# A change to a kernel

A Trainium2 kernel in raw Bass. Each change is traced through the code before it is run; then its result is given, and at the end why.

## The kernel

This version passes the check below. Parts that the changes do not touch are left out, as marked.

~~~python
from contextlib import ExitStack
import concourse.bass as bass
from concourse import mybir
F32 = mybir.dt.float32
BF16 = mybir.dt.bfloat16
I32 = mybir.dt.int32
ALU = mybir.AluOpType
ACT = mybir.ActivationFunctionType
AX_X = mybir.AxisListType.X
P = 128
BIG = 1.0e30
def gnn_layer(nc, x, src, dst, etype, w_q, w_k, w_v, attn_bias, out_w, out_b, gamma, beta, out):
    N, HID = x.shape
    E = src.shape[0]
    R, H, _, D = w_q.shape
    RH = R * H
    TILES = -(-N // P)
    NPAD = TILES * P
    LASTN = N - (TILES - 1) * P
    ROWS = -(-E // P)
    FULL = E // P
    TAIL = E - FULL * P
    B = 4
    STEPS = -(-(ROWS + TILES - 1) // (2 * B)) * 2 * B
    NB = STEPS // B
    NI = NB // 2
# ... lines 27 to 52 stand in the diff
        def sem(name):
# ... lines 54 to 60 stand in the diff
        ident = sb("ident", [P, P])
        ones = sb("ones", [P, P])
        step_id = sb("step_id", [P, ROWT])
# ... lines 64 to 80 left out
        tile_i = sb("tile_i", [1, RROWS], I32)
        crow = sb("crow", [1, RROWS])
        cplus = sb("cplus", [1, RROWS])
# ... lines 84 to 106 stand in the diff
        shl = flat_l[:, 0:2 * ROWT * P].rearrange("p (n k e) -> p n k e", n=2, k=ROWT)
        ints = erow[:].rearrange("p k a e -> p (k a e)")
# ... lines 109 to 112 left out
        fell = sb("fell", [P, 1])
        unsorted_i = sb("unsorted_i", [1, 1], I32)
        oh_lo, oh_lo_t, dst_rep, same, below, above = (flat_a[:, n * P:(n + 1) * P] for n in range(6))
        count, prefix, start, oh_hi, here = (flat_l[:, n * TILES:(n + 1) * TILES] for n in range(5))
# ... lines 117 to 145 stand in the diff
        s = {n: sem(n) for n in (
# ... lines 147 to 158 stand in the diff
        def upto(b):
            return b + CREDIT + 1
# ... lines 161 to 169 stand in the diff
            sp.dma_start(chk[0:CHK_P - 1, CHK_C:CHK_C + 1], dst[CHK_C:E].rearrange("(p c) -> p c", c=CHK_C)[:, 0:1],
                         allow_slow_non_contiguous=True).then_inc(s["s_chk"], 16)
# ... lines 172 to 183 left out
                    sp.sem_inc(s["sp_turn"], 1)
# ... lines 185 to 188 left out
                    sp.sem_inc(s["sp_turn"], 1)
# ... lines 190 to 195 left out
            sp.wait_ge(s["sch"], DLOC_DONE)
            sp.dma_start(dflat[:, 1:ROWT * P * P + 1].rearrange("o (k p e) -> (o p) k e", k=ROWT, e=P), erf[:, 3, :, :]).then_inc(s["s_dfl"], 16)
            sp.dma_start(dflat[:, 0:1], neg5[:, 0:1]).then_inc(s["s_dfl"], 16)
            sp.dma_start(dflat[:, ROWT * P * P + 1:ROWT * P * P + 2], neg5[:, 1:2]).then_inc(s["s_dfl"], 16)
# ... lines 200 to 205 stand in the diff
                done = s["tab_out0"] if j == 0 else s["tab_out1"]
                sp.wait_ge(s["tab_dve"], len(DVE_R) * (t + 1))
                sp.sem_inc(s["sp_turn"], 1)
                sp.wait_ge(s["tab_act"], len(ACT_R) * (t + 1))
                sp.sem_inc(s["sp_turn"], 1)
# ... lines 211 to 218 left out
                    sp.sem_inc(s["sp_turn"], 1)
# ... lines 220 to 223 left out
            for t in range(TILES - 3, TILES):
# ... lines 225 to 230 stand in the diff
            sp.wait_ge(s["s_out"], 32)
        @block.gpsimd
        def _(pool):
# ... lines 234 to 236 left out
            nc.gpsimd.memset(neg5[:], -5.0e5).then_inc(s["s_pad"], 1)
# ... lines 238 to 243 stand in the diff
            nc.gpsimd.affine_select(out=ident[:], in_=ident[:], compare_op=ALU.not_equal, fill=1.0, base=0,
# ... lines 245 to 267 left out
            with pool.Fori(0, NI) as i:
                for j in range(2):
# ... lines 270 to 272 left out
                    done = s["kq0"] if j == 0 else s["kq1"]
# ... lines 274 to 276 left out
            with pool.Fori(0, NB // 4) as i:
                for q in range(4):
                    pool.wait_ge(s["vist_ready"], upto(4 * i + q))
                    pool.sem_inc(s["pool_turn"], 1)
                    for k in range(B):
                        nc.gpsimd.indirect_dma_start(vg[:, q, k, :], None, v_tab,
# ... lines 283 to 289 stand in the diff
                    act.dma_start(kst[:, j, r, HID:KW], attn_bias[r:r + 1, :].broadcast_to((P, H))).then_inc(s["s_bias"], 16)
            for n, w in ((0, w_k), (1, w_v), (2, w_q)):
                for r in range(R):
                    act.dma_start(w_all[:, r, n, :].rearrange("k (h d) -> k h d", h=H), w[r].rearrange("h k d -> k h d")).then_inc(s["s_w"], 16)
# ... lines 294 to 312 left out
            act.wait_ge(s["edges_rdy"], 1)
            def stage_indices(b, j):
                nc.scalar.copy(ist[:, j, 0, :], kidx[:, bass.ds(B * b, B)])
# ... lines 316 to 354 stand in the diff
            for q in range(2):
                stage_value_indices(q, q)
            with act.Fori(0, NB // 4) as i:
                for q in range(4):
                    b = 4 * i + q
                    act.wait_ge(s["wv_ready"], upto(b - 2))
                    act.sem_inc(s["act_turn"], 1)
# ... lines 362 to 368 stand in the diff
                    act.wait_ge(s["o_mm"], t - 1)
                nc.scalar.copy(agt[:, t % 2, :], bank[t % 2][:, 0:P]).then_inc(s["o_cp"], 1)
# ... lines 371 to 374 left out
        def _(pe):
            mm = nc.tensor.matmul
            for name in ("mlt_ready", "fb_ready", "tmax_mm", "c_ohtp", "c_ex", "c_den", "d_ohtp", "d_ex", "v_mm"):
                pe.sem_inc(s[name], CREDIT)
# ... lines 379 to 385 stand in the diff
            pe.wait_ge(s["s_const"], 4)
            pe.wait_ge(s["chk_done"], 2)
            mm(bank[0][0:1, 0:1], fell[0:CHK_P, :], ones[0:CHK_P, 0:1], start=True, stop=True).then_inc(s["fell_ps"], 1)
# ... lines 389 to 392 left out
                    pe.sem_inc(s["pe_turn"], 1)
# ... lines 394 to 400 left out
                    pe.sem_inc(s["pe_turn"], 1)
# ... lines 402 to 405 left out
                    pe.sem_inc(s["pe_turn"], 1)
                    mm(bank[2][:, 0:TILES], oh_lo_t, start, start=True, stop=True).then_inc(s["sort_rk"], 1)
            pe.wait_ge(s["sch"], CPLUS_DONE)
            mm(bank[0][:, 0:RROWS], ones[0:1, :], cplus[:], start=True, stop=True).then_inc(s["sch_ps"], 1)
            pe.wait_ge(s["sch"], ADDR_DONE)
            for n in range(2):
# ... lines 412 to 418 stand in the diff
                    pe.wait_ge(s["sch"], SHIFT_DONE)
                if n >= 2:
                    pe.wait_ge(s["tr_sb"], n - 1)
                for k in range(ROWT):
                    last = nc.tensor.transpose(bank[3 + n % 2][:, k * P:(k + 1) * P], erf[:, n, k, :], ident[:])
# ... lines 424 to 442 left out
            with pe.Fori(1, TILES // 2) as i:
                for j in range(2):
# ... lines 445 to 525 stand in the diff
                pe.sem_inc(s["pe_turn"], 1)
                for k in range(B):
                    last = mm(agg_ps[:, bass.ds(at[k], HID)], oh[:, q, k, :], prod[:, q % 2, k, :],
# ... lines 529 to 545 left out
            for t in range(TILES):
                if t >= 2:
                    pe.wait_ge(s["o_cp"], t - 1)
                nc.tensor.transpose(bank[t % 2][:, 0:P], agg[:, t, :], ident[:]).then_inc(s["o_tr"], 1)
                if t >= 1:
                    project(t - 1)
            project(TILES - 1)
# ... lines 553 to 559 stand in the diff
                    self.sem, self.n, self.base = s[name], 0, base
                def link(self, ins):
                    self.n += 1
                    ins.then_inc(self.sem, 1)
                    dve.wait_ge(self.sem, self.base + self.n)
# ... lines 565 to 628 left out
            sch = Chain("sch")
# ... lines 630 to 638 left out
                V.tensor_scalar(less[:, k, :], bank[0][:, 0:RROWS], step_id[:, k:k + 1], None, ALU.is_lt).then_inc(s["dve_turn"], 1)
# ... lines 640 to 642 left out
            sch.link(V.tensor_copy(row_i[:], row_f[:]))
            assert sch.n == ROWI_DONE
# ... lines 645 to 658 stand in the diff
            sch.link(V.tensor_tensor(erf[:, 0, :, :], erf[:, 0, :, :], esf[:, :, 2, :], ALU.add))
            sch.link(V.tensor_scalar(erf[:, 1, :, :], esf[:, :, 1, :], float(R), None, ALU.mult))
            sch.link(V.tensor_tensor(erf[:, 1, :, :], erf[:, 1, :, :], esf[:, :, 2, :], ALU.add))
            sch.link(V.tensor_copy(erf[:, 2, :, :], esf[:, :, 2, :]))
# ... lines 663 to 676 stand in the diff
            V.tensor_scalar(tpen[:], tmask[:], 1.0, BIG, ALU.subtract, ALU.mult).then_inc(s["edges_rdy"], 1)
            dve.wait_ge(s["s_wot"], 1)
            V.tensor_copy(wo_t[:], bank[7][:, 0:P]).then_inc(s["dve_turn"], 1)
            V.memset(fwd[:, 1, B * P - 1:B * P], -BIG).then_inc(s["dve_turn"], 1)
            V.memset(x_n[:, TILES - 1, :], 0.0).then_inc(s["dve_turn"], 1)
            dve.wait_ge(s["s_bias"], 32 * R)
            def table_tile(t, j, free):
                if free is not None:
                    dve.wait_ge(*free)
                for r in DVE_R:
# ... lines 687 to 689 left out
                    V.tensor_scalar(qst[:, j, r, :], bank[r][:, 2 * HID:3 * HID], SCALE, None, ALU.mult).then_inc(s["tab_dve"], 1)
            for t in range(2):
                table_tile(t, t, None)
            with dve.Fori(1, TILES // 2) as i:
# ... lines 694 to 700 stand in the diff
                last.then_inc(done, 1)
# ... lines 702 to 773 stand in the diff
                dve.wait_ge(s["v_mm"], upto(b - 2))
                dve.wait_ge(s[f"v{slot}"], landed)
# ... lines 776 to 834 left out
~~~

## The check

Each version is built for the chip and then run in the instruction-level simulator with its race detector on. The run must end, and the outputs must be finite and agree with the reference within bounds. A version can fail by a data race, a semaphore race, a deadlock, NaN or inf, wrong values, a read of memory that it has not written, or a refusal by the build. The simulator fills memory that was never written with NaN and refuses most reads of bytes that still belong to an earlier tile.

## Change 1, to the kernel above

~~~diff
--- before.py
+++ after.py
@@ -27,26 +27,29 @@
     ROWT = -(-STEPS // P)
     RROWS = ROWS + 1
     KW = HID + H
-    PERB = 12
-    TBANKS = -(-TILES // PERB)
+    LAG = 24
+    SPAN = B * (LAG - 2) - (B - 1)
+    WIN = B * RH
     SCALE = 1.0 / (D ** 0.5)
     DVE_R = list(range(0, R, 2))
     ACT_R = list(range(1, R, 2))
     CPLUS_DONE = 3
     ROWI_DONE = CPLUS_DONE + 5
-    ADDR_DONE = ROWI_DONE + 4 + 2 * (TBANKS - 1)
+    ADDR_DONE = ROWI_DONE + 4
     DLOC_DONE = ADDR_DONE + 7
     SHIFT_DONE = DLOC_DONE + 3
     CHK_P = max(p for p in range(1, P + 1) if E % p == 0)
     CHK_C = E // CHK_P
     assert CHK_C + 10 <= ROWT * 3 * P
-    assert HID == P and H * D == P and 0 < TAIL < P and B * P == 512 and PERB * RH <= 512
+    assert HID == P and H * D == P and 0 < TAIL < P and B * P == 512
+    assert LAG % 2 == 0 and SPAN + 1 < STEPS
     rec = nc.dram_tensor("edge_rows", [RROWS, 3 * P], I32).ap()
     srt = nc.dram_tensor("sorted_edge_rows", [ROWS, 3 * P], I32).ap()
     k_tab = nc.dram_tensor("k_table", [NPAD * R, KW], F32).ap()
     v_tab = nc.dram_tensor("v_table", [NPAD * R, HID], F32).ap()
     q_tab = nc.dram_tensor("q_table", [NPAD * R, HID], F32).ap()
     dflat = nc.dram_tensor("local_dst", [1, ROWT * P * P + 2], F32).ap()
+    pen_rows = nc.dram_tensor("run_penalty", [1, ROWT * P * P], F32).ap()
     with ExitStack() as ctx:
         def sb(name, shape, dt=F32):
             return ctx.enter_context(nc.sbuf_tensor(name, shape, dt))
@@ -54,7 +57,8 @@
             return ctx.enter_context(nc.semaphore(name))
         psum = ctx.enter_context(nc.psum_tensor("psum", [P, 8 * 512], F32))
         bank = [psum[:, 512 * n:512 * (n + 1)] for n in range(8)]
-        node_ps = psum[:, 5 * 512:8 * 512]
+        ml_ps, back_ps, win_t = (bank[0], bank[1]), bank[2], bank[3][:, 0:WIN]
+        turn_ps, exp_ps, win_d = (bank[4], bank[5]), bank[6], bank[7][:, 0:WIN]
         agg_ps = psum[:, 0:TILES * HID]
         iota_n = sb("iota_n", [P, P])
         iota_i = sb("iota_i", [P, P], I32)
@@ -84,23 +88,26 @@
         row_f = sb("row_f", [P, ROWT])
         row_i = sb("row_i", [P, ROWT], I32)
         tile_f = sb("tile_f", [P, ROWT])
-        ge1 = sb("ge1", [P, ROWT])
-        ge2 = sb("ge2", [P, ROWT])
         addr2 = sb("addr2", [P, ROWT, 2])
         addr_row = sb("addr_row", [1, 2, ROWT * P], I32)
+        rel_row = sb("rel_row", [1, STEPS], I32)
+        acc_row = sb("acc_row", [1, NB + 1], I32)
+        spans = sb("spans", [1, STEPS - SPAN - 1])
+        long_i = sb("long_i", [1, 2], I32)
+        zeros = sb("zeros", [1, WIN], BF16)
         erow = sb("erow", [P, ROWT, 3, P], I32)
         kidx = sb("kidx", [P, ROWT * P])
         qidx = sb("qidx", [P, ROWT * P])
         ety = sb("ety", [P, ROWT * P])
         dloc = sb("dloc", [P, ROWT * P])
-        pen = sb("pen", [P, ROWT * P])
         islast = sb("islast", [P, ROWT * P])
         tmask = sb("tmask", [P, STEPS, R])
         tpen = sb("tpen", [P, STEPS, R])
         logit = sb("logit", [P, STEPS, H])
         prob = sb("prob", [P, STEPS, H])
-        attn = sb("attn", [P, STEPS, H])
-        flat_l, flat_p, flat_a = (t[:].rearrange("p s h -> p (s h)") for t in (logit, prob, attn))
+        work = sb("work", [P, 2 * B * (KW + HID) + 2 * B * HID + 4 * B * P])
+        flat_l, flat_p = (t[:].rearrange("p s h -> p (s h)") for t in (logit, prob))
+        flat_a = work[:]
         erf = flat_p[:, 0:6 * ROWT * P].rearrange("p (n k e) -> p n k e", n=6, k=ROWT)
         esf = flat_a[:, 0:3 * ROWT * P].rearrange("p (k n e) -> p k n e", k=ROWT, n=3)
         less = flat_a[:, 3 * ROWT * P:3 * ROWT * P + ROWT * RROWS].rearrange("p (k c) -> p k c", k=ROWT)
@@ -117,29 +124,31 @@
         dst_f, lo_f, hi_f, before, rank, spot_f = (flat_l[:, 5 * TILES + n:5 * TILES + n + 1] for n in range(6))
         lo_i, hi_i, rank_i = (ints[:, CHK_C + 7 + n:CHK_C + 8 + n] for n in range(3))
         ist = sb("ist", [P, 2, 2, B], I32)
-        pst = sb("pst", [P, 2, B])
-        ring = sb("ring", [P, 2 * B * (KW + HID)])
+        ring = work[:, 0:2 * B * (KW + HID)]
         kg = ring[:, 0:2 * B * KW].rearrange("p (j b c) -> p j b c", j=2, b=B)
         qg = ring[:, 2 * B * KW:].rearrange("p (j b c) -> p j b c", j=2, b=B)
         vg = ring[:, 0:4 * B * HID].rearrange("p (j b c) -> p j b c", j=4, b=B)
-        prod = sb("prod", [P, 2, B, HID])
+        prod = work[:, 2 * B * (KW + HID):2 * B * (KW + 2 * HID)].rearrange("p (j b c) -> p j b c", j=2, b=B)
         lsum = sb("lsum", [P, 2, B, H])
         ml = sb("ml", [P, 2, B, R, H])
-        oh = sb("oh", [P, 4, B, P])
-        oht = sb("oht", [P, 2, B, P], BF16)
+        oh = work[:, 2 * B * (KW + 2 * HID):].rearrange("p (j b n) -> p j b n", j=4, b=B)
+        oht = sb("oht", [P, 2, B, P])
+        oht_v = sb("oht_v", [P, 2, B, P], BF16)
         pen_s = sb("pen_s", [RH, 2, B * P])
         fwd = sb("fwd", [RH, 2, B * P])
         fe = sb("fe", [P, 2, B, RH])
-        sel = sb("sel", [P, 2, B * R, 3 * H])
+        sel3 = sb("sel3", [P, 2, B * R, 3 * H])
+        sel = sb("sel", [P, 2, B * R, H])
         tsel = sb("tsel", [P, 2, B, H])
         zed = sb("zed", [P, 2, B, H])
         pm = sb("pm", [P, 2, B, R, H])
         att = sb("att", [P, 2, B, H])
-        node_f = sb("node_f", [P, TBANKS * 512])
-        node3 = sb("node3", [P, TBANKS * 512 // H, 3, H], BF16)
+        node_max = sb("node_max", [P, (TILES + B - 1) * RH])
+        node_sum = sb("node_sum", [P, (TILES + B - 1) * RH])
+        node3 = sb("node3", [P, TILES * R, 3, H], BF16)
         agg = logit[:].rearrange("p s h -> p (s h)")[:, 0:TILES * HID].rearrange("p (t c) -> p t c", t=TILES)
         hh = prob[:].rearrange("p s h -> p (s h)")[:, 0:TILES * HID].rearrange("p (t c) -> p t c", t=TILES)
-        sq = attn[:].rearrange("p s h -> p (s h)")[:, 0:TILES * HID].rearrange("p (t c) -> p t c", t=TILES)
+        sq = work[:, 0:TILES * HID].rearrange("p (t c) -> p t c", t=TILES)
         agt = sb("agt", [P, 2, P])
         mu = sb("mu", [P, TILES])
         var = sb("var", [P, TILES])
@@ -147,12 +156,12 @@
             "s_x s_xs0 s_xs1 s_w s_wo s_vecs s_bias s_pad s_ip s_rec s_lastd s_const s_id s_wot "
             "s_chk chk_done fell_ps flag_rdy in_order sort_mask sort_in sort_dve sort_oh sort_zero sort_cnt sort_add sort_base sort_start "
             "sort_t sort_tc sort_rk sort_spot sort_out sort_placed sort_back "
-            "sch sch_ps s_erow s_dfl s_shl addr_ps addr_rdy tr_ps tr_sb edges_rdy zero_rdy "
+            "sch sch_ps s_erow s_dfl s_shl s_prow pen0 pen1 addr_ps addr_rdy tr_ps tr_sb edges_rdy zero_rdy "
             "xt_ps xt_sb tab_mm tab_dve tab_act tab_out0 tab_out1 "
-            "ist_ready pst_ready kq0 kq1 logit_done ml_ready oh_ready mlt_ready pens_ready f_ready fb_ready fe_ready tmax_mm "
-            "nmax_rdy dve_b dve_c dve_d dve_v dve_t "
+            "ist_ready kq0 kq1 logit_done ml_ready oh_ready mlt_ready f_ready fb_ready fe_ready tmax_mm "
+            "long_rdy t_acc d_acc win_zero dve_b dve_c dve_d dve_v dve_t "
             "c_oh c_ohtp c_oht c_ex c_sel c_z c_p c_pm c_den "
-            "nden_rdy zero2 split1 split2 attn_done d_oh d_ohtp d_oht d_ex d_sel "
+            "nden_rdy split d_oh d_ohtp d_oht d_ex d_sel "
             "vist_ready v0 v1 v2 v3 wv_ready v_mm agg_rdy "
             "o_tr o_cp o_mm o_ev fin s_out sq_ask sq_got pool_turn act_turn sp_turn pe_turn dve_turn").split()}
         CREDIT = 4
@@ -161,9 +170,14 @@
         x_full = x[0:(TILES - 1) * P, :].rearrange("(t p) d -> p t d", p=P)
         out_full = out[0:(TILES - 1) * P, :].rearrange("(t p) d -> p t d", p=P)
         block = ctx.enter_context(nc.Block())
-        def addr_of(pe, which, step):
-            return pe.value_load(addr_row[0:1, which, bass.ds(step, 1)], min_val=0,
-                                 max_val=(TILES - 1) * P if which else (TBANKS - 1) * 512 + PERB * RH)
+        def pairs(engine, first, end, batch):
+            with engine.Fori(first // 2, end // 2) as i:
+                for j in range(2):
+                    batch(2 * i + j, j)
+        def short_of(engine):
+            return engine.value_load(long_i[0:1, 1:2], min_val=0, max_val=1)
+        def long_of(engine):
+            return engine.value_load(long_i[0:1, 0:1], min_val=0, max_val=1)
         @block.sync
         def _(sp):
             sp.dma_start(chk[:, 0:CHK_C], dst.rearrange("(p c) -> p c", p=CHK_P)).then_inc(s["s_chk"], 16)
@@ -200,6 +214,8 @@
             sp.wait_ge(s["s_dfl"], 48)
             sp.dma_start(shl[:, 0, :, :], dflat[:, 0:ROWT * P * P].rearrange("o (k p e) -> (o p) k e", k=ROWT, e=P)).then_inc(s["s_shl"], 16)
             sp.dma_start(shl[:, 1, :, :], dflat[:, 2:ROWT * P * P + 2].rearrange("o (k p e) -> (o p) k e", k=ROWT, e=P)).then_inc(s["s_shl"], 16)
+            sp.wait_ge(s["sch"], SHIFT_DONE)
+            sp.dma_start(pen_rows.rearrange("o (k p e) -> (o p) k e", k=ROWT, e=P), erf[:, 5, :, :]).then_inc(s["s_prow"], 16)
             def load_tile(t, j):
                 sp.dma_start(xs[:, j, :], x[bass.ds(t * P, P), :]).then_inc(s["s_xs0"] if j == 0 else s["s_xs1"], 16)
             def store_tile(t, j):
@@ -225,6 +241,16 @@
                 store_tile(t, t % 2)
             sp.dma_start(x_n[:, 0:TILES - 1, :], x_full).then_inc(s["s_x"], 16)
             sp.dma_start(x_n[0:LASTN, TILES - 1, :], x[(TILES - 1) * P:N, :]).then_inc(s["s_x"], 16)
+            def load_penalty(b, j):
+                sp.dma_start(pen_s[:, j, :], pen_rows[:, bass.ds(B * P * b, B * P)].broadcast_to((RH, B * P))).then_inc(s["pen0"] if j == 0 else s["pen1"], 16)
+            sp.wait_ge(s["s_prow"], 16)
+            load_penalty(0, 0)
+            load_penalty(1, 1)
+            with sp.Fori(0, NI - 1) as i:
+                for j in range(2):
+                    sp.wait_ge(s["f_ready"], upto(2 * i + j))
+                    sp.sem_inc(s["sp_turn"], 1)
+                    load_penalty(2 * i + j + 2, j)
             sp.wait_ge(s["fin"], 1)
             sp.dma_start(out_full, sq[:, 0:TILES - 1, :]).then_inc(s["s_out"], 16)
             sp.dma_start(out[(TILES - 1) * P:N, :], sq[0:LASTN, TILES - 1, :]).then_inc(s["s_out"], 16)
@@ -238,6 +264,7 @@
             nc.gpsimd.iota(iota_i[:], [[1, P]], base=0, channel_multiplier=0).then_inc(s["s_const"], 1)
             nc.gpsimd.iota(crow_i[:], [[1, RROWS]], base=0, channel_multiplier=0).then_inc(s["s_const"], 1)
             nc.gpsimd.iota(step_i[:], [[P, ROWT]], base=0, channel_multiplier=1).then_inc(s["s_const"], 1)
+            nc.gpsimd.memset(zeros[:], 0.0)
             nc.gpsimd.memset(ones[:], 1.0).then_inc(s["s_const"], 1)
             nc.gpsimd.memset(ident[:], 0.0).then_inc(s["s_id"], 1)
             pool.wait_ge(s["s_id"], 1)
@@ -283,7 +310,7 @@
                                                      bass.IndirectOffsetOnAxis(ap=ist[:, q // 2, q % 2, k:k + 1], axis=0)).then_inc(s[f"v{q}"], 16)
         @block.scalar
         def _(act):
-            for name in ("ist_ready", "pst_ready", "pens_ready", "fe_ready", "c_oht", "c_p", "d_oht", "vist_ready"):
+            for name in ("ist_ready", "fe_ready", "c_oht", "c_p", "d_oht", "vist_ready"):
                 act.sem_inc(s[name], CREDIT)
             for j in range(2):
                 for r in range(R):
@@ -316,39 +343,48 @@
                 nc.scalar.copy(ist[:, j, 1, :], qidx[:, bass.ds(B * b, B)]).then_inc(s["ist_ready"], 1)
             stage_indices(0, 0)
             stage_indices(1, 1)
-            with act.Fori(0, NI) as i:
-                for j in range(2):
-                    b = 2 * i + j
-                    act.wait_ge(s["logit_done"], upto(b))
-                    act.sem_inc(s["act_turn"], 1)
-                    stage_indices(b + 2, j)
-                    act.wait_ge(s["mlt_ready"], upto(b - 2))
-                    act.sem_inc(s["act_turn"], 1)
-                    nc.scalar.copy(pst[:, j, :], pen[:, bass.ds(B * b, B)]).then_inc(s["pst_ready"], 1)
-                    act.wait_ge(s["mlt_ready"], upto(b))
-                    nc.scalar.copy(pen_s[:, j, :], bank[2 + j][0:RH, :]).then_inc(s["pens_ready"], 1)
-                    act.wait_ge(s["tmax_mm"], upto(b - 2))
-                    act.wait_ge(s["fb_ready"], upto(b))
-                    act.sem_inc(s["act_turn"], 1)
-                    for k in range(B):
-                        last = nc.scalar.activation(fe[:, j, k, :], bank[4][:, (j * B + k) * RH:(j * B + k + 1) * RH], ACT.Copy,
-                                                    scale=islast[:, bass.ds(B * b + k, 1)])
-                    last.then_inc(s["fe_ready"], 1)
-            def one_hot_back(b, j, ready, done, used):
-                act.wait_ge(used, upto(b - 2))
-                act.wait_ge(ready, upto(b))
-                nc.scalar.copy(oht[:, j, :, :].rearrange("p b n -> p (b n)"), bank[j]).then_inc(done, 1)
+            def logits_batch(b, j):
+                act.wait_ge(s["logit_done"], upto(b))
+                act.sem_inc(s["act_turn"], 1)
+                stage_indices(b + 2, j)
+            def last_edges(b, j):
+                act.wait_ge(s["tmax_mm"], upto(b - 2))
+                act.wait_ge(s["fb_ready"], upto(b))
+                act.sem_inc(s["act_turn"], 1)
+                for k in range(B):
+                    last = nc.scalar.activation(fe[:, j, k, :], back_ps[:, (j * B + k) * RH:(j * B + k + 1) * RH], ACT.Copy,
+                                                scale=islast[:, bass.ds(B * b + k, 1)])
+                last.then_inc(s["fe_ready"], 1)
+            def one_hot_back(b, j):
+                act.wait_ge(s["c_ex"], upto(b - 2))
+                act.wait_ge(s["c_ohtp"], upto(b))
+                nc.scalar.copy(oht[:, j, :, :].rearrange("p b n -> p (b n)"), turn_ps[j]).then_inc(s["c_oht"], 1)
             def exponential(b, j):
                 act.wait_ge(s["c_z"], upto(b))
                 act.sem_inc(s["act_turn"], 1)
                 nc.scalar.activation(prob[:, bass.ds(B * b, B), :], zed[:, j, :, :], ACT.Exp).then_inc(s["c_p"], 1)
-            one_hot_back(0, 0, s["c_ohtp"], s["c_oht"], s["c_ex"])
-            with act.Fori(0, NI - 1) as i:
-                for j in range(2):
-                    one_hot_back(2 * i + j + 1, 1 - j, s["c_ohtp"], s["c_oht"], s["c_ex"])
-                    exponential(2 * i + j, j)
-            one_hot_back(NB - 1, 1, s["c_ohtp"], s["c_oht"], s["c_ex"])
-            exponential(NB - 2, 0)
+            def both_batches(b, j):
+                logits_batch(b, j)
+                exponential(b - LAG, j)
+                last_edges(b, j)
+                one_hot_back(b - LAG + 1, 1 - j)
+            def logits_only(b, j):
+                logits_batch(b, j)
+                last_edges(b, j)
+            def softmax_only(b, j):
+                one_hot_back(b + 1, 1 - j)
+                exponential(b, j)
+            pairs(act, 0, LAG, logits_only)
+            act.wait_ge(s["long_rdy"], 1)
+            with act.If(short_of(act) > 0):
+                one_hot_back(0, 0)
+                pairs(act, LAG, NB, both_batches)
+            with act.If(long_of(act) > 0):
+                pairs(act, LAG, NB, logits_only)
+                one_hot_back(0, 0)
+                pairs(act, 0, NB - LAG, softmax_only)
+            pairs(act, NB - LAG, NB - 2, softmax_only)
+            softmax_only(NB - 2, 0)
             exponential(NB - 1, 1)
             def stage_value_indices(b, q):
                 nc.scalar.copy(ist[:, q // 2, q % 2, :], kidx[:, bass.ds(B * b, B)]).then_inc(s["vist_ready"], 1)
@@ -362,7 +398,7 @@
                     stage_value_indices(b + 2, (q + 2) % 4)
                     act.wait_ge(s["d_ex"], upto(b - 2))
                     act.wait_ge(s["d_ohtp"], upto(b))
-                    nc.scalar.copy(oht[:, q % 2, :, :].rearrange("p b n -> p (b n)"), bank[7]).then_inc(s["d_oht"], 1)
+                    nc.scalar.copy(oht_v[:, q % 2, :, :].rearrange("p b n -> p (b n)"), bank[7]).then_inc(s["d_oht"], 1)
             for t in range(TILES):
                 act.wait_ge(s["o_tr"], t + 1)
                 if t >= 2:
@@ -379,7 +415,11 @@
             def addrs_of(which, b):
                 return nc.values_load_multi_w_load_instructions(
                     addr_row[0:1, which, bass.ds(B * b, B)], engines=[mybir.EngineType.PE], min_val=0,
-                    max_val=(TILES - 1) * P if which else TBANKS * 512 - RH, skip_runtime_bounds_check_because="tiles are clamped to TILES - 1 when the schedule is made")[1]
+                    max_val=(TILES - 1) * (P if which else RH), skip_runtime_bounds_check_because="tiles are clamped to TILES - 1 when the schedule is made")[1]
+            def window_addrs_of(b):
+                return nc.values_load_multi_w_load_instructions(
+                    rel_row[0:1, bass.ds(B * b, B)], engines=[mybir.EngineType.PE], min_val=0, max_val=WIN - RH,
+                    skip_runtime_bounds_check_because="a step is at most one node tile on from the step before")[1]
             pe.wait_ge(s["s_id"], 2)
             pe.wait_ge(s["s_wo"], 16)
             nc.tensor.transpose(bank[7][:, 0:P], wo_raw[:], ident[:]).then_inc(s["s_wot"], 1)
@@ -412,7 +452,7 @@
                 for k in range(ROWT):
                     last = mm(bank[1 + n][0:1, k * P:(k + 1) * P], addr2[:, k, n:n + 1], ident[:], start=True, stop=True)
             last.then_inc(s["addr_ps"], 1)
-            for n in range(6):
+            for n in range(5):
                 if n == 0:
                     pe.wait_ge(s["sch"], DLOC_DONE)
                 if n == 4:
@@ -445,81 +485,97 @@
                     table_tile(2 * i + j, j, 16 * i + 16, False)
             table_tile(TILES - 1, 0, 16 * (TILES // 2 + 1), False)
             pe.wait_ge(s["zero_rdy"], 1)
-            with pe.Fori(0, NI) as i:
-                for j in range(2):
-                    b = 2 * i + j
-                    at = addrs_of(0, b)
-                    pe.wait_ge(s["pst_ready"], upto(b))
-                    pe.wait_ge(s["f_ready"], upto(b - 2))
-                    pe.wait_ge(s["ml_ready"], upto(b))
-                    pe.sem_inc(s["pe_turn"], 1)
-                    for k in range(B):
-                        nc.tensor.transpose(bank[j][0:RH, k * P:(k + 1) * P], ml[:, j, k, :, :].rearrange("p r h -> p (r h)"), ident[:])
-                    for k in range(B):
-                        last = nc.tensor.transpose(bank[2 + j][0:RH, k * P:(k + 1) * P], pst[:, j, k:k + 1].broadcast_to((P, RH)), ident[:])
-                    last.then_inc(s["mlt_ready"], 1)
-                    pe.wait_ge(s["fe_ready"], upto(b - 2))
-                    pe.wait_ge(s["f_ready"], upto(b))
-                    pe.sem_inc(s["pe_turn"], 1)
-                    for k in range(B):
-                        last = nc.tensor.transpose(bank[4][:, (j * B + k) * RH:(j * B + k + 1) * RH], fwd[:, j, k * P:(k + 1) * P], ident[0:RH, 0:RH])
-                    last.then_inc(s["fb_ready"], 1)
-                    pe.wait_ge(s["oh_ready"], upto(b))
-                    pe.wait_ge(s["fe_ready"], upto(b))
-                    pe.sem_inc(s["pe_turn"], 1)
-                    for k in range(B):
-                        last = mm(node_ps[:, bass.ds(at[k], RH)], oh[:, j, k, :], fe[:, j, k, :],
-                                  start=False, stop=True, skip_group_check=True)
-                    last.then_inc(s["tmax_mm"], 1)
-            def turn(b, out_bank, j4, made, turned):
-                pe.wait_ge(made, upto(b))
-                for k in range(B):
-                    last = nc.tensor.transpose(out_bank[:, k * P:(k + 1) * P], oh[:, j4, k, :], ident[:])
-                last.then_inc(turned, 1)
-            def expand(b, out_bank, j, back, expanded):
-                at = addrs_of(0, b)
-                pe.wait_ge(back, upto(b))
+            def masked_logits(b, j):
+                pe.wait_ge(s["f_ready"], upto(b - 2))
+                pe.wait_ge(s["ml_ready"], upto(b))
                 pe.sem_inc(s["pe_turn"], 1)
                 for k in range(B):
-                    last = mm(out_bank[:, 3 * k * RH:3 * (k + 1) * RH], oht[:, j, k, :],
-                              node3[:].rearrange("p g n h -> p (g n h)")[:, bass.ds(at[k] * 3, 3 * RH)], start=True, stop=True)
-                last.then_inc(expanded, 1)
-            def add_up(b, j, j4):
-                at = addrs_of(0, b)
+                    last = nc.tensor.transpose(ml_ps[j][0:RH, k * P:(k + 1) * P], ml[:, j, k, :, :].rearrange("p r h -> p (r h)"), ident[:])
+                last.then_inc(s["mlt_ready"], 1)
+            def maxima_back(b, j):
+                pe.wait_ge(s["fe_ready"], upto(b - 2))
+                pe.wait_ge(s["f_ready"], upto(b))
+                pe.sem_inc(s["pe_turn"], 1)
+                for k in range(B):
+                    last = nc.tensor.transpose(back_ps[:, (j * B + k) * RH:(j * B + k + 1) * RH], fwd[:, j, k * P:(k + 1) * P], ident[0:RH, 0:RH])
+                last.then_inc(s["fb_ready"], 1)
+            def to_nodes(window, at, one_hot, values, done):
+                mm(window, zeros[0:1, 0:P], zeros[0:1, :], start=True, stop=True)
+                for k in range(B):
+                    last = mm(window[:, bass.ds(at[k], RH)], one_hot[:, k, :], values[:, k, :],
+                              start=False, stop=True, skip_group_check=True)
+                last.then_inc(done, 1)
+            def maxima_to_nodes(b, j):
+                at = window_addrs_of(b)
+                pe.wait_ge(s["oh_ready"], upto(b))
+                pe.wait_ge(s["t_acc"], upto(b))
+                pe.wait_ge(s["fe_ready"], upto(b))
+                pe.sem_inc(s["pe_turn"], 1)
+                to_nodes(win_t, at, oh[:, j, :, :], fe[:, j, :, :], s["tmax_mm"])
+            def sums_to_nodes(b, j):
+                at = window_addrs_of(b)
+                pe.wait_ge(s["d_acc"], upto(b))
                 pe.wait_ge(s["c_pm"], upto(b))
                 pe.sem_inc(s["pe_turn"], 1)
+                to_nodes(win_d, at, oh[:, 2 + j, :, :], pm[:, j, :, :, :].rearrange("p b r h -> p b (r h)"), s["c_den"])
+            def turn_c(b, j):
+                pe.wait_ge(s["c_oht"], upto(b - 2))
+                pe.wait_ge(s["c_oh"], upto(b))
                 for k in range(B):
-                    last = mm(node_ps[:, bass.ds(at[k], RH)], oh[:, j4, k, :],
-                              pm[:, j, k, :, :].rearrange("p r h -> p (r h)"), start=False, stop=True, skip_group_check=True)
-                last.then_inc(s["c_den"], 1)
-            pe.wait_ge(s["nmax_rdy"], 1)
-            def turn_c(b, q):
-                pe.wait_ge(s["c_oht"], upto(b - 2))
-                turn(b, bank[q % 2], q % 4, s["c_oh"], s["c_ohtp"])
-            def expand_c(b, q):
-                pe.wait_ge(s["c_sel"], upto(b - 2))
-                expand(b, bank[2 + q % 2], q % 2, s["c_oht"], s["c_ex"])
-            turn_c(0, 0)
-            expand_c(0, 0)
-            turn_c(1, 1)
-            expand_c(1, 1)
-            with pe.Fori(0, NB // 4 - 1) as i:
-                for q in range(4):
-                    b = 4 * i + q + 1
-                    turn_c(b + 1, q + 2)
-                    add_up(b - 1, q % 2, q)
-                    expand_c(b + 1, q + 2)
-            for b in range(NB - 3, NB - 1):
-                turn_c(b + 1, b + 1)
-                add_up(b - 1, (b - 1) % 2, (b - 1) % 4)
-                expand_c(b + 1, b + 1)
-            add_up(NB - 2, 0, 2)
-            add_up(NB - 1, 1, 3)
+                    last = nc.tensor.transpose(turn_ps[j][:, k * P:(k + 1) * P], oh[:, 2 + j, k, :], ident[:])
+                last.then_inc(s["c_ohtp"], 1)
+            def expand_c(b, j, maxima):
+                at = addrs_of(0, b)
+                pe.wait_ge(s["c_sel"], upto(b - 1))
+                pe.wait_ge(s["c_oht"], upto(b))
+                pe.wait_ge(s["t_acc"], upto(maxima + 1))
+                pe.sem_inc(s["pe_turn"], 1)
+                for k in range(B):
+                    last = mm(exp_ps[:, k * RH:(k + 1) * RH], oht[:, j, k, :], node_max[:, bass.ds(at[k], RH)], start=True, stop=True)
+                last.then_inc(s["c_ex"], 1)
+            def both_batches(b, j):
+                masked_logits(b, j)
+                maxima_back(b, j)
+                sums_to_nodes(b - LAG, j)
+                maxima_to_nodes(b, j)
+                turn_c(b - LAG + 1, 1 - j)
+                expand_c(b - LAG + 1, 1 - j, b - 1)
+            def logits_only(b, j):
+                masked_logits(b, j)
+                maxima_back(b, j)
+                maxima_to_nodes(b, j)
+            def softmax_only(b, j):
+                turn_c(b + 1, 1 - j)
+                expand_c(b + 1, 1 - j, NB - 1)
+                sums_to_nodes(b, j)
+            pairs(pe, 0, LAG, logits_only)
+            pe.wait_ge(s["long_rdy"], 1)
+            with pe.If(short_of(pe) > 0):
+                turn_c(0, 0)
+                expand_c(0, 0, LAG - 2)
+                pairs(pe, LAG, NB, both_batches)
+            with pe.If(long_of(pe) > 0):
+                pairs(pe, LAG, NB, logits_only)
+                turn_c(0, 0)
+                expand_c(0, 0, NB - 1)
+                pairs(pe, 0, NB - LAG, softmax_only)
+            pairs(pe, NB - LAG, NB - 2, softmax_only)
+            softmax_only(NB - 2, 0)
+            sums_to_nodes(NB - 1, 1)
             pe.wait_ge(s["nden_rdy"], 1)
             def turn_and_expand_d(b, q):
                 pe.wait_ge(s["d_sel"], upto(b - 1))
-                turn(b, bank[7], q, s["d_oh"], s["d_ohtp"])
-                expand(b, bank[7], q % 2, s["d_oht"], s["d_ex"])
+                pe.wait_ge(s["d_oh"], upto(b))
+                for k in range(B):
+                    last = nc.tensor.transpose(bank[7][:, k * P:(k + 1) * P], oh[:, q, k, :], ident[:])
+                last.then_inc(s["d_ohtp"], 1)
+                at = addrs_of(0, b)
+                pe.wait_ge(s["d_oht"], upto(b))
+                pe.sem_inc(s["pe_turn"], 1)
+                for k in range(B):
+                    last = mm(bank[7][:, 3 * k * RH:3 * (k + 1) * RH], oht_v[:, q % 2, k, :],
+                              node3[:].rearrange("p g n h -> p (g n h)")[:, bass.ds(at[k] * 3, 3 * RH)], start=True, stop=True)
+                last.then_inc(s["d_ex"], 1)
             def aggregate(b, q):
                 at = addrs_of(1, b)
                 pe.wait_ge(s["wv_ready"], upto(b))
@@ -553,7 +609,7 @@
         @block.vector
         def _(dve):
             V = nc.vector
-            for name in ("logit_done", "ml_ready", "oh_ready", "f_ready", "c_oh", "c_sel", "c_z", "c_pm", "d_oh", "d_sel", "wv_ready"):
+            for name in ("logit_done", "ml_ready", "oh_ready", "f_ready", "t_acc", "d_acc", "c_oh", "c_sel", "c_z", "c_pm", "d_oh", "d_sel", "wv_ready"):
                 dve.sem_inc(s[name], CREDIT)
             class Chain:
                 def __init__(self, name, base=0):
@@ -645,14 +701,22 @@
             sch.link(V.tensor_tensor(tile_f[:], step_id[:], row_f[:], ALU.subtract))
             sch.link(V.tensor_scalar(tile_f[:], tile_f[:], float(TILES - 1), None, ALU.min))
             sch.link(V.tensor_scalar(addr2[:, :, 0], tile_f[:], float(RH), None, ALU.mult))
-            for m in range(1, TBANKS):
-                sch.link(V.tensor_scalar(ge1[:], tile_f[:], float(PERB * m), float(512 - PERB * RH), ALU.is_ge, ALU.mult))
-                sch.link(V.tensor_tensor(addr2[:, :, 0], addr2[:, :, 0], ge1[:], ALU.add))
             sch.link(V.tensor_scalar(addr2[:, :, 1], tile_f[:], float(P), None, ALU.mult))
             assert sch.n == ADDR_DONE
             dve.wait_ge(s["addr_ps"], 1)
             V.tensor_copy(addr_row[:, 0, :], bank[1][0:1, :]).then_inc(s["addr_rdy"], 1)
             V.tensor_copy(addr_row[:, 1, :], bank[2][0:1, :]).then_inc(s["addr_rdy"], 1)
+            dve.wait_ge(s["addr_rdy"], 2)
+            by_batch = addr_row[:, 0, 0:STEPS].rearrange("o (b k) -> o b k", k=B)
+            V.tensor_tensor(rel_row[:].rearrange("o (b k) -> o b k", k=B), by_batch, by_batch[:, :, 0:1].broadcast_to((1, NB, B)), ALU.subtract).then_inc(s["addr_rdy"], 1)
+            V.memset(acc_row[:, 0:1], 0).then_inc(s["addr_rdy"], 1)
+            V.tensor_copy(acc_row[:, 1:NB + 1], by_batch[:, :, 0]).then_inc(s["addr_rdy"], 1)
+            V.tensor_tensor(spans[:], addr_row[:, 0, 0:STEPS - SPAN - 1], addr_row[:, 0, SPAN + 1:STEPS], ALU.is_equal).then_inc(s["addr_rdy"], 1)
+            dve.wait_ge(s["addr_rdy"], 6)
+            V.tensor_reduce(fell[0:1, :], spans[:], AX_X, ALU.max).then_inc(s["addr_rdy"], 1)
+            dve.wait_ge(s["addr_rdy"], 7)
+            V.tensor_copy(long_i[:, 0:1], fell[0:1, :])
+            V.tensor_scalar(long_i[:, 1:2], fell[0:1, :], 0.0, None, ALU.is_equal).then_inc(s["long_rdy"], 1)
             dve.wait_ge(s["s_erow"], 16 * ROWT)
             sch.link(V.tensor_copy(esf[:], erow[:]))
             sch.link(V.tensor_scalar(erf[:, 0, :, :], esf[:, :, 0, :], float(R), None, ALU.mult))
@@ -663,14 +727,14 @@
             sch.link(V.tensor_tensor(erf[:, 3, :, :], esf[:, :, 1, :], addr2[:, :, 1:2].broadcast_to((P, ROWT, P)), ALU.subtract))
             assert sch.n == DLOC_DONE
             dve.wait_ge(s["s_shl"], 32)
-            sch.link(V.tensor_tensor(erf[:, 4, :, :], erf[:, 3, :, :], shl[:, 0, :, :], ALU.not_equal))
-            sch.link(V.tensor_scalar(erf[:, 4, :, :], erf[:, 4, :, :], -BIG, None, ALU.mult))
-            sch.link(V.tensor_tensor(erf[:, 5, :, :], erf[:, 3, :, :], shl[:, 1, :, :], ALU.not_equal))
+            sch.link(V.tensor_tensor(erf[:, 4, :, :], erf[:, 3, :, :], shl[:, 1, :, :], ALU.not_equal))
+            sch.link(V.tensor_tensor(erf[:, 5, :, :], erf[:, 3, :, :], shl[:, 0, :, :], ALU.not_equal))
+            sch.link(V.tensor_scalar(erf[:, 5, :, :], erf[:, 5, :, :], -BIG, None, ALU.mult))
             assert sch.n == SHIFT_DONE
-            for n, t in enumerate((kidx, qidx, ety, dloc, pen, islast)):
+            for n, t in enumerate((kidx, qidx, ety, dloc, islast)):
                 dve.wait_ge(s["tr_ps"], n + 1)
                 V.tensor_copy(t[:], bank[3 + n % 2]).then_inc(s["tr_sb"], 1)
-            dve.wait_ge(s["tr_sb"], 6)
+            dve.wait_ge(s["tr_sb"], 5)
             for r in range(R):
                 V.tensor_scalar(tmask[:, :, r], ety[:, 0:STEPS], float(r), None, ALU.is_equal).then_inc(s["dve_turn"], 1)
             dve.wait_ge(s["dve_turn"], ROWT + R)
@@ -694,7 +758,13 @@
                 for j in range(2):
                     table_tile(2 * i + j, j, (s["tab_out0"] if j == 0 else s["tab_out1"], 48 * i))
             table_tile(TILES - 1, 0, (s["tab_out0"], 48 * (TILES // 2)))
-            V.memset(node_ps, 0.0).then_inc(s["zero_rdy"], 1)
+            V.memset(node_max[:], 0.0).then_inc(s["win_zero"], 1)
+            V.memset(node_sum[:], 0.0).then_inc(s["win_zero"], 1)
+            V.memset(win_d, 0.0).then_inc(s["win_zero"], 1)
+            dve.wait_ge(s["tab_act"], len(ACT_R) * TILES)
+            V.memset(win_t, 0.0).then_inc(s["zero_rdy"], 1)
+            dve.wait_ge(s["win_zero"], 3)
+            dve.wait_ge(s["zero_rdy"], 1)
             def one_hots(b, slot, done):
                 for k in range(B):
                     last = V.tensor_scalar(oh[:, slot, k, :], iota_n[:], dloc[:, bass.ds(B * b + k, 1)], None, ALU.is_equal)
@@ -702,72 +772,102 @@
             def per_type(t, b):
                 return t[:, bass.ds(B * b, B), :].unsqueeze(3).broadcast_to((P, B, R, H))
             PER_B = 3
-            with dve.Fori(0, NI) as i:
-                for j in range(2):
-                    b = 2 * i + j
-                    c = Chain("dve_b", PER_B * b)
-                    dve.wait_ge(s["kq0"] if j == 0 else s["kq1"], 32 * B * i + 32 * B)
-                    c.link(V.tensor_tensor(prod[:, j, :, :], kg[:, j, :, 0:HID], qg[:, j, :, :], ALU.mult))
-                    c.link(V.tensor_reduce(lsum[:, j, :, :], prod[:, j, :, :].rearrange("p b (h d) -> p b h d", h=H), AX_X, ALU.add))
-                    V.tensor_tensor(logit[:, bass.ds(B * b, B), :], lsum[:, j, :, :], kg[:, j, :, HID:KW], ALU.add).then_inc(s["logit_done"], 1)
-                    dve.wait_ge(s["tmax_mm"], upto(b - 2))
-                    dve.wait_ge(s["logit_done"], upto(b))
-                    c.link(V.tensor_tensor(ml[:, j, :, :, :], logit[:, bass.ds(B * b, B), :].unsqueeze(2).broadcast_to((P, B, R, H)),
-                                           per_type(tmask, b), ALU.mult))
-                    V.tensor_tensor(ml[:, j, :, :, :], ml[:, j, :, :, :], per_type(tpen, b), ALU.add).then_inc(s["ml_ready"], 1)
-                    one_hots(b, j, s["oh_ready"])
-                    dve.wait_ge(s["f_ready"], upto(b - 1))
-                    dve.wait_ge(s["mlt_ready"], upto(b))
-                    dve.wait_ge(s["pens_ready"], upto(b))
-                    V.tensor_tensor_scan(fwd[:, j, :], pen_s[:, j, :], bank[j][0:RH, :], fwd[:, 1 - j, B * P - 1:B * P],
-                                         ALU.add, ALU.max).then_inc(s["f_ready"], 1)
-                    assert c.n == PER_B
-            def split_nodes(tag):
-                c = Chain(tag)
-                f = node_f[:].rearrange("p (g h) -> p g h", h=H)
-                c.link(V.tensor_copy(node_f[:], node_ps))
-                c.link(V.tensor_copy(node3[:, :, 0, :], f))
-                c.link(V.tensor_tensor(f, f, node3[:, :, 0, :], ALU.subtract))
-                c.link(V.tensor_copy(node3[:, :, 1, :], f))
-                c.link(V.tensor_tensor(f, f, node3[:, :, 1, :], ALU.subtract))
-                c.link(V.tensor_copy(node3[:, :, 2, :], f))
-            def pick_type(c, b, j, src_bank, expanded, taken):
+            def logits_batch(b, j):
+                c = Chain("dve_b", PER_B * b)
+                dve.wait_ge(s["kq0"] if j == 0 else s["kq1"], 16 * B * (b - j) + 32 * B)
+                c.link(V.tensor_tensor(prod[:, j, :, :], kg[:, j, :, 0:HID], qg[:, j, :, :], ALU.mult))
+                c.link(V.tensor_reduce(lsum[:, j, :, :], prod[:, j, :, :].rearrange("p b (h d) -> p b h d", h=H), AX_X, ALU.add))
+                V.tensor_tensor(logit[:, bass.ds(B * b, B), :], lsum[:, j, :, :], kg[:, j, :, HID:KW], ALU.add).then_inc(s["logit_done"], 1)
+                dve.wait_ge(s["tmax_mm"], upto(b - 2))
+                dve.wait_ge(s["logit_done"], upto(b))
+                c.link(V.tensor_tensor(ml[:, j, :, :, :], logit[:, bass.ds(B * b, B), :].unsqueeze(2).broadcast_to((P, B, R, H)),
+                                       per_type(tmask, b), ALU.mult))
+                V.tensor_tensor(ml[:, j, :, :, :], ml[:, j, :, :, :], per_type(tpen, b), ALU.add).then_inc(s["ml_ready"], 1)
+                one_hots(b, j, s["oh_ready"])
+                assert c.n == PER_B
+            def scan(b, j):
+                dve.wait_ge(s["f_ready"], upto(b - 1))
+                dve.wait_ge(s["fb_ready"], upto(b - 2))
+                dve.wait_ge(s["pen0"] if j == 0 else s["pen1"], 8 * (b - j) + 16)
+                dve.wait_ge(s["mlt_ready"], upto(b))
+                V.tensor_tensor_scan(fwd[:, j, :], pen_s[:, j, :], ml_ps[j][0:RH, :], fwd[:, 1 - j, B * P - 1:B * P],
+                                     ALU.add, ALU.max).then_inc(s["f_ready"], 1)
+            def take_window(b, nodes, window, summed, taken):
+                at = dve.value_load(acc_row[0:1, bass.ds(b, 1)], min_val=0, max_val=(TILES - 1) * RH)
+                dve.wait_ge(taken, upto(b - 1))
+                dve.sem_inc(s["dve_turn"], 1)
+                dve.wait_ge(summed, upto(b - 1))
+                dve.sem_inc(s["dve_turn"], 1)
+                V.tensor_tensor(nodes[:, bass.ds(at, WIN)], nodes[:, bass.ds(at, WIN)], window, ALU.add).then_inc(taken, 1)
+            def pick_type(c, b, sel, src_bank, parts, tsel, expanded, taken):
                 dve.wait_ge(expanded, upto(b))
-                c.link(V.tensor_tensor(sel[:, j, :, :], src_bank[:, 0:3 * B * RH].rearrange("p (g n) -> p g n", n=3 * H),
-                                       tmask[:].rearrange("p s r -> p (s r)")[:, bass.ds(B * R * b, B * R)].unsqueeze(2).broadcast_to((P, B * R, 3 * H)),
+                c.link(V.tensor_tensor(sel, src_bank[:, 0:parts * B * RH].rearrange("p (g n) -> p g n", n=parts * H),
+                                       tmask[:].rearrange("p s r -> p (s r)")[:, bass.ds(B * R * b, B * R)].unsqueeze(2).broadcast_to((P, B * R, parts * H)),
                                        ALU.mult))
                 dve.sem_inc(taken, 1)
-                c.link(V.tensor_reduce(tsel[:, j, :, :], sel[:, j, :, :].rearrange("p (b r) (n h) -> p b h (r n)", b=B, h=H), AX_X, ALU.add))
-            dve.wait_ge(s["tmax_mm"], upto(NB - 1))
-            split_nodes("split1")
-            V.memset(node_ps, 0.0).then_inc(s["nmax_rdy"], 1)
+                c.link(V.tensor_reduce(tsel, sel.rearrange("p (b r) (n h) -> p b h (r n)", b=B, h=H), AX_X, ALU.add))
             PER_C = 3
-            def softmax_batch(b, j, slot, ahead):
+            def shifted_logits(b, j):
                 c = Chain("dve_c", PER_C * b)
-                pick_type(c, b, j, bank[2 + j], s["c_ex"], s["c_sel"])
+                pick_type(c, b, sel[:, j, :, :], exp_ps, 1, tsel[:, j, :, :], s["c_ex"], s["c_sel"])
                 c.link(V.tensor_tensor(zed[:, j, :, :], logit[:, bass.ds(B * b, B), :], tsel[:, j, :, :], ALU.subtract))
                 V.tensor_scalar(zed[:, j, :, :], zed[:, j, :, :], 0.0, None, ALU.min).then_inc(s["c_z"], 1)
+                assert c.n == PER_C
+            def exponentials_by_type(b, j):
                 dve.wait_ge(s["c_den"], upto(b - 2))
-                if ahead:
-                    one_hots(b + 2, (slot + 2) % 4, s["c_oh"])
                 dve.wait_ge(s["c_p"], upto(b))
                 V.tensor_tensor(pm[:, j, :, :, :], prob[:, bass.ds(B * b, B), :].unsqueeze(2).broadcast_to((P, B, R, H)),
                                 per_type(tmask, b), ALU.mult).then_inc(s["c_pm"], 1)
-                assert c.n == PER_C
-            one_hots(0, 0, s["c_oh"])
-            one_hots(1, 1, s["c_oh"])
-            with dve.Fori(0, NB // 4 - 1) as i:
-                for j4 in range(4):
-                    softmax_batch(4 * i + j4, j4 % 2, j4, True)
-            for j4 in range(4):
-                softmax_batch(NB - 4 + j4, j4 % 2, j4, j4 < 2)
-            dve.wait_ge(s["c_den"], upto(NB - 1))
-            split_nodes("split2")
+            def take_max(b):
+                take_window(b, node_max, win_t, s["tmax_mm"], s["t_acc"])
+            def take_sum(b):
+                take_window(b, node_sum, win_d, s["c_den"], s["d_acc"])
+            def both_batches(b, j):
+                logits_batch(b, j)
+                take_max(b)
+                shifted_logits(b - LAG, j)
+                scan(b, j)
+                exponentials_by_type(b - LAG, j)
+                take_sum(b - LAG)
+                one_hots(b - LAG + 1, 3 - j, s["c_oh"])
+            def logits_only(b, j):
+                logits_batch(b, j)
+                take_max(b)
+                scan(b, j)
+            def softmax_only(b, j):
+                shifted_logits(b, j)
+                take_sum(b)
+                one_hots(b + 1, 3 - j, s["c_oh"])
+                exponentials_by_type(b, j)
+            pairs(dve, 0, LAG, logits_only)
+            dve.wait_ge(s["long_rdy"], 1)
+            with dve.If(short_of(dve) > 0):
+                one_hots(0, 2, s["c_oh"])
+                pairs(dve, LAG, NB, both_batches)
+                take_max(NB)
+            with dve.If(long_of(dve) > 0):
+                pairs(dve, LAG, NB, logits_only)
+                take_max(NB)
+                one_hots(0, 2, s["c_oh"])
+                pairs(dve, 0, NB - LAG, softmax_only)
+            pairs(dve, NB - LAG, NB - 2, softmax_only)
+            softmax_only(NB - 2, 0)
+            shifted_logits(NB - 1, 1)
+            take_sum(NB - 1)
+            exponentials_by_type(NB - 1, 1)
+            take_sum(NB)
+            c = Chain("split")
+            sums = node_sum[:, 0:TILES * RH].rearrange("p (g h) -> p g h", h=H)
+            dve.wait_ge(s["d_acc"], upto(NB))
+            for n in range(2):
+                c.link(V.tensor_copy(node3[:, :, n, :], sums))
+                c.link(V.tensor_tensor(sums, sums, node3[:, :, n, :], ALU.subtract))
+            c.link(V.tensor_copy(node3[:, :, 2, :], sums))
             V.memset(psum[:, 0:7 * 512], 0.0).then_inc(s["nden_rdy"], 1)
             PER_D = 5
             def value_batch(b, j, slot, ahead, landed):
                 c = Chain("dve_d", PER_D * b)
-                pick_type(c, b, j, bank[7], s["d_ex"], s["d_sel"])
+                pick_type(c, b, sel3[:, j, :, :], bank[7], 3, tsel[:, j, :, :], s["d_ex"], s["d_sel"])
                 c.link(V.tensor_scalar(tsel[:, j, :, :], tsel[:, j, :, :], 1e-12, None, ALU.add))
                 c.link(V.reciprocal(tsel[:, j, :, :], tsel[:, j, :, :]))
                 c.link(V.tensor_tensor(att[:, j, :, :], prob[:, bass.ds(B * b, B), :], tsel[:, j, :, :], ALU.mult))
~~~

### Trace

1. Hunks in order.
- Constants: LAG=24, SPAN=85, WIN=4·RH; ADDR_DONE changes; `pen_rows` added in DRAM.
- PSUM: ml 0/1, back 2, win_t 3, turn 4/5, exp 6, win_d 7.
- SBUF: `work` now holds the setup scratch, ring, prod, oh and sq. New: `rel_row`, `acc_row`, `spans`, `long_i`, `zeros`, `node_max`, `node_sum`, `oht_v`, `sel3`.
- Semaphores: `s_prow pen0 pen1 long_rdy t_acc d_acc win_zero split` in; `pst_ready pens_ready nmax_rdy` and others out.
- SP: stores the penalties and reloads them per batch. Pool: memset of `zeros`.
- ACT, PE, DVE: logits and softmax loops fused at lag 24, with a runtime long/short choice; windows added into SBUF.
- DVE setup: address rows, span test, shifts swapped, five transposes copied out instead of six.

2. Counts. After ROWI_DONE the linked operations are subtract, min, mult, mult: 4, as ADDR_DONE says. The three shift links match SHIFT_DONE. Transpose n=4 waits SHIFT_DONE and copies `islast`, now `erf[:,4]` against `shl[:,1]` (the next edge). `erf[:,5]` against `shl[:,0]` (the previous edge) times -BIG is the penalty. The names agree. PER_B is prod, lsum, ml = 3; PER_C is sel, tsel, zed = 3.

3. Shapes. The old assert 12·RH <= 512 bounds RH at 42. `zeros[0:1, 0:P]` needs WIN >= 128, so RH >= 32. PERB=12 fits RH=40 (512//40=12), giving WIN=160. The value itself is not printed. With 40, back_ps uses 320 columns, exp_ps 160, and the D expansion 480, all under 512. Window addresses reach 3·RH, plus RH = WIN. `node_max` has (TILES+3)·RH columns, and the top access is (TILES-1)·RH + 4·RH: exact fit. `node3` at 3·(TILES-1)·RH + 3·RH is also exact.

4. Does `work` hold its aliases? It has 8·264+1024+2048 = 5184 columns with H=8. agg_ps lies within seven banks, so TILES <= 28 and sq needs <= 3584. ROWT <= 4, so esf takes 1536 and less about 2000. Both fit. SBUF shrinks by attn, ring, prod and oh as separate tensors, and the additions are smaller.

5. Do the `work` aliases collide in time? esf and less are read by DVE before `edges_rdy`; the index copies that feed gathers follow `act.wait_ge(s["edges_rdy"], 1)`. Within `work`, ring, prod and oh are disjoint. vg overlays kg/qg as before and is released by `vist_ready`, staged after the last exponential. sq is written in unprinted lines; its guard is not shown in place.

6. `zeros` has no increment. Pool then runs `memset(ones).then_inc(s_const)`, the fourth increment after iota_i, crow_i and step_i, and PE waits for 4. The Trainium skill warns that Pool cores are not synchronised with each other, but each core takes its own share in order and completion needs all eight. So ones complete implies zeros written.

7. Penalty path. SP waits SHIFT_DONE, stores `erf[:,5]`, and waits `s_prow` 16 before loading. Flat index step·128+e matches the load at 512·b. Batch 0: pen0 reaches 16 and DVE waits 8·0+16. Batch 2: the load follows f_ready upto(0)=5, and DVE waits 32. Last trip i=NI-2, j=1 loads NB-1. The scan of b follows the wait on pen, so no two loads on one semaphore are in flight together. prob overwrites erf only after scans that needed these loads. The scan overwrites `fwd[:, j]` only after fb_ready upto(b-2).

8. Windows, first trips. take_max(0): t_acc and tmax_mm need upto(-1)=4, met by the credits. It adds the memset zeros at acc_row[0]=0. t_acc becomes 5, and PE's maxima_to_nodes(0) waits 5. The start=True matmul zeroes all WIN columns and sets their bits, so the four later ones accumulate. take_max(1) waits tmax_mm 5 and uses acc_row[1], batch 0's address. Last: take_max(NB) reads acc_row[NB], inside NB+1 entries. win_d repeats this with d_acc and c_den.

9. PSUM before batch 0. ACT evacuates odd banks of the tables, so could PE overwrite bank 1 or DVE clear bank 3 too early? `dve.wait_ge(s["tab_act"], len(ACT_R) * TILES)` precedes the win_t memset, whose zero_rdy PE waits for. Bank 7's memset was inside the old node_ps memset at the same place. In bank 2, ACT's read of b-1 ends before PE writes b, because maxima_to_nodes(b-1) waited fe_ready.

10. Is node_max complete, and unraced, when expanded? At trip b, batch b-23 ends at step 4b-89. On the short path no step shares a tile with the step 86 on, so its tile ends before 4b-3. PE waits t_acc upto(b): take_max(b) is done, covering steps to 4b-1. A concurrent take_max(b+1) writes from the tile of step 4b upward, a strictly later tile. First use: expand_c(0) waits take_max(23), covering steps to 91 against a needed 88. The long path waits take_max(NB).

11. Cycle search, short path, trip b. DVE: logits(b), take_max(b) on tmax_mm(b-1), shifted(b-24) on c_ex(b-24) from PE's trip b-1. ACT's exponential(b-24) needs only that. DVE scan(b) needs mlt(b), first in PE's trip. PE's back(b) needs the scan; sums need c_pm and d_acc, both after the scan with no PE need from this trip; maxima need fe_ready, from ACT after fb_ready. turn needs one_hots, last on DVE and waiting only c_den(b-25). No cycle.

12. Long path and tail. softmax_only on DVE makes c_oh(b+1) before waiting c_p(b); ACT copies b+1 and then exponentiates b; PE turns and expands b+1 before sums(b). No cycle. The short loop leaves one-hots and expansions up to NB-24, where the tail starts. oh slots: 2+j for b, 3-j for b+1; the prior reader is covered by take_sum's c_den wait.

13. Other reuse. zed[j] is rewritten after c_p(b-2) was awaited; pm[j] after c_den(b-2); oht[j] after c_ex(b-2); exp_ps after c_sel(b-1); turn_ps[j] after c_oht(b-2). `rel_row` is read after zero_rdy, behind addr_rdy 6. The long_i copy precedes the incrementing write on strict-FIFO VectorE.

14. D phase. The split waits d_acc upto(NB), NB+1 additions. Clearing banks 0-6 follows, then nden_rdy. As the Trainium skill says, start=False onto zeros gives the same sum with the written bit set or clear. oht_v is bf16 like node3, and oht fp32 like node_max, so no matmul mixes operands.

15. Nothing found fails. The riskiest access is PE's read of node_max while DVE adds windows; `V.tensor_tensor(spans[:], ...)` with `pe.wait_ge(s["t_acc"], upto(maxima + 1))` closes it. Residual risk lies in unprinted sizes, the sq guard, and the builder's handling of the two If blocks. The forecast is a pass.

Verdict before the run: it passes the check (chance of passing: 82 in 100).

### Result

The version passed the check.

## Why change 1 passed

A near version failed with a data race:

~~~text
PsumBankConflict: PSUM bank conflict (core 0): DVE WRITE(psum) and the earlier Activation READ(psum) both use PSUM bank 3, partitions 0-31, and nothing orders them: the earlier instruction is Activation instruction #204 and engine DVE is only synchronized with Activation instructions through #198.
Prior Instruction I-597 : ACT Activation out=[dt.float32@qst_set+384:[[1280, 128], [1, 128]]] in=[dt.float32@psum_set+1792:[[4096, 128], [1, 128]], 0, 0.25, 0] func=ActivationFunctionType.Identity  update:S[tab_act]++1
Current Instruction I-3945 : DVE Memset out=[dt.float32@psum_set+1536:[[4096, 128], [1, 160]]] mode=Const constant=0  update:S[zero_rdy]++1
~~~

From that version to this one:

~~~diff
--- before.py
+++ after.py
@@ -509,5 +509,5 @@
                 at = window_addrs_of(b)
                 pe.wait_ge(s["oh_ready"], upto(b))
-                pe.wait_ge(s["t_acc"], upto(b - 1))
+                pe.wait_ge(s["t_acc"], upto(b))
                 pe.wait_ge(s["fe_ready"], upto(b))
                 pe.sem_inc(s["pe_turn"], 1)
@@ -515,5 +515,5 @@
             def sums_to_nodes(b, j):
                 at = window_addrs_of(b)
-                pe.wait_ge(s["d_acc"], upto(b - 1))
+                pe.wait_ge(s["d_acc"], upto(b))
                 pe.wait_ge(s["c_pm"], upto(b))
                 pe.sem_inc(s["pe_turn"], 1)
@@ -529,5 +529,5 @@
                 pe.wait_ge(s["c_sel"], upto(b - 1))
                 pe.wait_ge(s["c_oht"], upto(b))
-                pe.wait_ge(s["t_acc"], upto(maxima))
+                pe.wait_ge(s["t_acc"], upto(maxima + 1))
                 pe.sem_inc(s["pe_turn"], 1)
                 for k in range(B):
@@ -762,4 +762,5 @@
             V.memset(node_sum[:], 0.0).then_inc(s["win_zero"], 1)
             V.memset(win_d, 0.0).then_inc(s["win_zero"], 1)
+            dve.wait_ge(s["tab_act"], len(ACT_R) * TILES)
             V.memset(win_t, 0.0).then_inc(s["zero_rdy"], 1)
             dve.wait_ge(s["win_zero"], 3)
@@ -794,5 +795,5 @@
             def take_window(b, nodes, window, summed, taken):
                 at = dve.value_load(acc_row[0:1, bass.ds(b, 1)], min_val=0, max_val=(TILES - 1) * RH)
-                dve.wait_ge(taken, upto(b - 2))
+                dve.wait_ge(taken, upto(b - 1))
                 dve.sem_inc(s["dve_turn"], 1)
                 dve.wait_ge(summed, upto(b - 1))
@@ -858,5 +859,5 @@
             c = Chain("split")
             sums = node_sum[:, 0:TILES * RH].rearrange("p (g h) -> p g h", h=H)
-            dve.wait_ge(s["d_acc"], upto(NB - 1))
+            dve.wait_ge(s["d_acc"], upto(NB))
             for n in range(2):
                 c.link(V.tensor_copy(node3[:, :, n, :], sums))
~~~

The logits loop reuses PSUM bank 3 as `win_t`, right after the table phase used the same banks. It could most easily break at `V.memset(win_t, 0.0)`. DVE and Activation split the table banks by `DVE_R` and `ACT_R`, so DVE's own order says nothing about Activation's last read of an odd bank.

The near version lacked `dve.wait_ge(s["tab_act"], len(ACT_R) * TILES)`. Its message names an Activation read at psum+1792, which is bank 3 (3·512 = 1536, columns 256 to 383), with `update:S[tab_act]++1`. The other side is the DVE memset at psum+1536, 160 columns, updating `zero_rdy`. The columns do not overlap, but the bank does. By the Trainium skill's PSUM page two engines must not use one bank × quadrant at once, reads included, so order is needed per bank; the message applies the same rule. The added wait gives it, and PE's `zero_rdy` wait passes it on.

The near diff also moves the `t_acc` and `d_acc` waits by one. `take_sum(b)` raises `d_acc` to b+5 = `upto(b)`. On the short path DVE makes `c_pm` of b before `take_sum(b)`, so `upto(b - 1)` would let PE clear `win_d` while DVE may still be adding it. For `win_t`, PE's `fe_ready` wait already follows `scan(b)`, which DVE issues after `take_max(b)`, so the moved `t_acc` wait states that order directly. That effect was not run; the message shows only bank 3.

On a chip. No chip run of this version is shown, and a pass in the simulator leaves that open.

The trace in hindsight. The forecast was right. Step 9 decided it: it asked whether DVE could clear bank 3 too early and closed this with the `tab_act` wait, exactly what the near version lacked. Steps 8 and 10 recount correctly: `t_acc` 4 then 5; batch b-23 ends at 4b-89; `take_max(23)` covers to step 91, needed 88.

Step 3's RH = 40 was a supposition; the message's 160-column memset confirms it. Step 4's "The additions are smaller" was never summed, and `work` takes back exactly ring, prod and oh; the run settles the fit. Step 5's sq guard rests on left-out lines; the run raised nothing there. Step 15's doubt over the two If blocks is settled for the path the test input took; the other path's execution is not shown.

To carry over. When a phase reuses PSUM banks that several engines evacuated before, check that the first new access waits for every engine's last access to that bank, even where the columns are disjoint.
